# A change to a kernel

A Trainium2 kernel in raw Bass. Each change is traced through the code before it is run; then its result is given, and at the end why.

## The inputs

From the reference program:

~~~python
kernel_name = 'mk_dlrm_tower_d1_rec_r8_466c62'
~~~

The reference program's inputs, by name, type and shape:

~~~text
dense_ctx: float32 [512, 16]
ids: int32 [512, 32]
tbl_0: float32 [125000, 64]
tbl_1: float32 [125000, 64]
tbl_2: float32 [125000, 64]
tbl_3: float32 [1000, 64]
tbl_4: float32 [12500, 64]
tbl_5: float32 [12500, 64]
tbl_6: float32 [1250, 64]
tbl_7: float32 [12500, 64]
tbl_8: float32 [1250, 64]
tbl_9: float32 [1000, 64]
tbl_10: float32 [1000, 64]
tbl_11: float32 [1000, 64]
tbl_12: float32 [12500, 64]
tbl_13: float32 [1250, 64]
tbl_14: float32 [1250, 64]
tbl_15: float32 [1250, 64]
tbl_16: float32 [1000, 64]
tbl_17: float32 [12500, 64]
tbl_18: float32 [12500, 64]
tbl_19: float32 [12500, 64]
tbl_20: float32 [1250, 64]
tbl_21: float32 [1250, 64]
tbl_22: float32 [1250, 64]
tbl_23: float32 [1250, 64]
tbl_24: float32 [1000, 64]
tbl_25: float32 [1250, 64]
tbl_26: float32 [1250, 64]
tbl_27: float32 [1000, 64]
tbl_28: float32 [1000, 64]
tbl_29: float32 [1250, 64]
tbl_30: float32 [1250, 64]
tbl_31: float32 [1250, 64]
W_top1: float32 [208, 512]
b_top1: float32 [512]
W_top2: float32 [512, 256]
b_top2: float32 [256]
W_top3: float32 [256, 1]
L0_rec_w0: float32 [128, 1024]
L0_rec_b0: float32 [128]
L0_rec_w1: float32 [128, 2048]
L0_rec_b1: float32 [128]
~~~

## The kernel

This version passes the check below. Lines that stand in the diff are not repeated here, as marked.

~~~python
from contextlib import ExitStack
import concourse.bass as bass
from concourse import mybir
import numpy as np
F32 = mybir.dt.float32
F32R = mybir.dt.float32r
I32 = mybir.dt.int32
ALU = mybir.AluOpType
ACT = mybir.ActivationFunctionType
AX_X = mybir.AxisListType.X
P = 128
B, F, D = 512, 32, 64
H = 64
NC = B // P
ND = 4
N = ND * P
# ... lines 17 to 46 stand in the diff
    if kind == "hi":
# ... lines 48 to 57 stand in the diff
    while at < 0:
        rel -= 1
        if g + rel < -1:
            return None
        at += len(pairs(g + rel))
    return rel, pairs(g + rel)[at]
def slot(g, name):
    return (sum(len(pairs(i)) for i in range(-1, g)) + pairs(g).index(name)) % SLOTS
class Step:
    def __init__(self, g, reg=None, reg0=0):
        self.g, self.reg, self.reg0 = g, reg, reg0
    def affine(self, value, per_turn):
        return value if self.reg is None else self.reg * per_turn + (value - per_turn * (self.reg0 // 2))
    def count(self, kind, rel=0, name=None):
        g = self.g + rel
        before = sum(len(events(kind, i)) for i in range(-1, g))
        own = events(kind, g)
        value = before + (len(own) if name is None else own.index(name) + 1)
        return self.affine(value, len(events(kind, self.g)) + len(events(kind, self.g + 1)))
    def nth(self, rel=0, per=1, off=0):
        return self.affine(per * (self.g + rel + 1) + off, 2 * per)
def need(eng, sem, value):
    if not isinstance(value, int) or value > 0:
        eng.wait_ge(sem, value)
def steps(eng, body):
    start, end = GA + 4, LAST - 3
    for g in range(start):
        body(Step(g))
    with eng.Fori(start // 2, end // 2) as turn:
        for u in range(2):
            body(Step(start + u, turn, start))
    for g in range(end, G):
        body(Step(g))
def view(t, offset, dims):
# ... lines 92 to 98 stand in the diff
        def sem(name):
            return ctx.enter_context(nc.semaphore(name))
        emb = sb("emb", [P, F, NC, D])
        idx = sb("idx", [P, NC, F], I32)
        wh = sb("wh", [P, T1 + T2, P], F32R)
        wl = sb("wl", [P, T1 + T2, P], F32R)
        wf = sb("wf", [P, 2 * len(WHOLE), P])
# ... lines 106 to 126 stand in the diff
        acc2 = sb("acc2", [P, NC, N])
        wt1a = sb("wt1a", [P, B])
        wt1b = sb("wt1b", [P, B])
        wt1c = sb("wt1c", [16, B])
        wt2 = sb("wt2", [P, 4, 256])
        wt3 = sb("wt3", [P, 2])
        bt1 = sb("bt1", [P, 4])
        bt2 = sb("bt2", [P, 2])
        dense = sb("dense", [P, NC, 16])
        denseT = sb("denseT", [16, B])
        xd_flat = xd[:].rearrange("p a t n -> p (a t n)")
        w0_twice = xd_flat[:, 0:2048]
        w0_ext = xd_flat[:, 2048:4096]
        w1_nat = xd_flat[:, 4096:6144]
        zf_flat = zf[:].rearrange("p a t n -> p (a t n)")
        w1_ext = zf_flat[:, 0:4096]
        sym = zf_flat[:, 4096:4096 + 512]
        sym16 = zf_flat[:, 4608:4608 + 128]
        acc2_flat = acc2[:].rearrange("p c n -> p (c n)")
        w1_rot = acc2_flat
        emb_flat = emb[:].rearrange("p f c d -> p (f c d)")
        zsum = emb_flat[:, 0:1024].rearrange("p (a n) -> p a n", a=2)
# ... lines 149 to 162 stand in the diff
        cin_in = sem("cin_in")
        top_in = sem("top_in")
        gathered = [sem("gathered%d" % c) for c in range(NC)]
        zeroed = sem("zeroed")
        w_doubled = sem("w_doubled")
        w_turned = sem("w_turned")
# ... lines 169 to 179 stand in the diff
        mult = sem("mult")
        hi = sem("hi")
# ... lines 182 to 192 stand in the diff
        dir2_ready = sem("dir2_ready")
        acc1_v, acc1_p = sem("acc1_v"), sem("acc1_p")
        acc2_v, acc2_p = sem("acc2_v"), sem("acc2_p")
        zsum_ready = sem("zsum_ready")
        dense_turned, dense_ready = sem("dense_turned"), sem("dense_ready")
        top_mm, top_act = sem("top_mm"), sem("top_act")
        y_ready, y_out = sem("y_ready"), sem("y_out")
        lo_sem = {"V": lo_v, "P": lo_p}
        lo_kind = {"V": "lo_v", "P": "lo_p"}
        def need_low(eng, st, rel, name):
# ... lines 203 to 217 stand in the diff
            else:
                need(eng, acc1_p, st.nth(rel, off=-GA))
        def need_acc2(eng, st, rel):
            if st.g + rel < GA:
                need(eng, acc2_v, st.nth(rel))
            else:
                need(eng, acc2_p, st.nth(rel, off=-GA))
        def chunk_sum(acc, st, rel):
            if st.reg is None:
                return acc[:, (st.g + rel) // GC, :]
            return acc[:, bass.ds(st.nth(rel - 1) // GC, 1), :].rearrange("p a n -> p (a n)")
        def add_dir2(eng, done, st, rel):
            eng.wait_ge(dir2_ready, st.nth(rel))
            s = chunk_sum(acc2, st, rel)
            if st.g + rel > 0:
                need_acc2(eng, st, rel - 1)
            eng.tensor_tensor(s, s, dir2[:, (st.g + rel) % 2, :], ALU.add).then_inc(done, 1)
        def add_dir1(eng, done, st):
            eng.wait_ge(dir1_ready, st.nth(1))
            s = chunk_sum(acc1, st, 0)
            if st.g > 0:
                need_acc1(eng, st, -1)
            eng.tensor_tensor(s, s, dir1[:], ALU.add).then_inc(done, 2)
        block = ctx.enter_context(nc.Block())
        @block.sync
# ... lines 243 to 249 stand in the diff
            sp.dma_start(bias0[:], b0.rearrange("(p a) -> p a", a=1)).then_inc(consts_in, 16)
            sp.dma_start(bias1[:], b1.rearrange("(p a) -> p a", a=1)).then_inc(consts_in, 16)
            for half in range(2):
                sp.dma_start(wt1a[H * half:H * half + H, :], W_top1[0:H, :]).then_inc(top_in, 16)
            sp.dma_start(wt1b[:], W_top1[H:H + P, :]).then_inc(top_in, 16)
            sp.dma_start(wt1c[:], W_top1[H + P:H + P + 16, :]).then_inc(top_in, 16)
            sp.dma_start(wt2[:], W_top2.rearrange("(k p) n -> p k n", p=P)).then_inc(top_in, 16)
            sp.dma_start(wt3[:], W_top3.rearrange("(k p) n -> p (k n)", p=P), allow_slow_non_contiguous=True).then_inc(top_in, 16)
            sp.dma_start(bt1[:], b_top1.rearrange("(k p) -> p k", p=P), allow_slow_non_contiguous=True).then_inc(top_in, 16)
            sp.dma_start(bt2[:], b_top2.rearrange("(k p) -> p k", p=P), allow_slow_non_contiguous=True).then_inc(top_in, 16)
            sp.dma_start(dense[:], dense_ctx.rearrange("(c p) n -> p c n", p=P)).then_inc(top_in, 16)
# ... lines 261 to 286 stand in the diff
                store_x(Step(k), 0)
                if k < 2:
                    load_x(Step(k), 0)
                if k == 1:
                    load_xe(Step(0), 0)
# ... lines 292 to 301 stand in the diff
            sp.wait_ge(y_out, 16)
        @block.gpsimd
        def _(pool):
            pool.wait_ge(ids_in, 16)
            for c in range(NC):
                for f in range(F):
                    pool.indirect_dma_start(
                        out=emb[:, f, c, :], out_offset=None, in_=tables[f],
                        in_offset=bass.IndirectOffsetOnAxis(ap=idx[:, c, f:f + 1], axis=0),
                    ).then_inc(gathered[c], 16)
            def low(st, rel, name):
                if mode(st.g + rel, name) != "P":
                    return
                s = slot(st.g + rel, name)
                pool.wait_ge(hi, st.count("hi", rel, name))
                pool.tensor_tensor(zl[:, s], zf[:, s], zh[:, s].bitcast(F32), ALU.subtract).then_inc(lo_p, 1)
            def step(st):
                if st.g < GA:
                    return
                for name in pairs(st.g):
                    low(st, 0, name)
                    if name == AFTER["add_dir2"] and st.g > GA:
                        add_dir2(pool, acc2_p, st, -1)
                    if name == AFTER["add_dir1"] and st.g % 2 == 0 and st.g < LAST:
                        add_dir1(pool, acc1_p, st)
            steps(pool, step)
            add_dir2(pool, acc2_p, Step(LAST), 0)
        @block.scalar
        def _(act):
            for b in range(5):
# ... lines 332 to 364 stand in the diff
                s = slot(st.g, name)
                act.wait_ge(mult, st.count("mult", 0, name))
                prev = back(st.g, name, SLOTS)
                if prev is not None:
                    act.wait_ge(used, st.count("used", *prev))
                act.activation(zh[:, s], zf[:, s], ACT.Copy).then_inc(hi, 1)
            def high_s(st):
                act.wait_ge(s_mult, st.nth(1))
                if st.g >= 0:
                    act.wait_ge(y1_ready, st.nth(0))
                act.activation(zS[:], zSf[:], ACT.Copy).then_inc(s_hi, 1)
            def finish_1(st):
                s = (st.g + 1) % 2
# ... lines 378 to 400 stand in the diff
            high_s(start)
            copy_xf(Step(2), 0)
            finish_1(start)
            def step(st):
# ... lines 405 to 414 stand in the diff
                        finish_2(st, -1)
                    if name == AFTER["finish_1"] and st.g < LAST:
# ... lines 417 to 424 stand in the diff
                act.wait_ge(top_mm, m + 1)
                act.activation(act1[:, m], top1[m], ACT.Relu, bias=bt1[:, m:m + 1]).then_inc(top_act, 1)
            for m in range(2):
# ... lines 428 to 437 stand in the diff
                            w0_twice[:, 0:1024].rearrange("p (h a f) -> p h a f", a=1, f=F)
                            .to_broadcast([P, F, 2, F])).then_inc(w_doubled, 1)
            dve.tensor_copy(w1_ext.rearrange("p (h a f) -> p h a f", a=2, f=F),
                            w1_nat.rearrange("p (h a f) -> p h a f", a=1, f=F)
                            .to_broadcast([P, H, 2, F])).then_inc(w_doubled, 1)
            dve.wait_ge(w_doubled, 2)
            straight = view(xd, 2048, [[1, 16], [2 * F + 1, F]])
            crossed = view(xd, 0, [[F, 16], [F + 1, F]])
            dve.tensor_tensor(sym.rearrange("p (r i) -> p r i", i=F), straight, crossed, ALU.add).then_inc(w_doubled, 1)
            dve.wait_ge(w_doubled, 3)
# ... lines 448 to 459 stand in the diff
                dve.tensor_tensor(wl[:, dst].rearrange("p t n -> p (t n)"), banks[b],
                                  wh[:, dst].rearrange("p t n -> p (t n)").bitcast(F32), ALU.subtract).then_inc(w_low, 1)
            dve.wait_ge(w_high, 7)
            dve.tensor_tensor(wS[32:64], wSf[32:64], wS[32:64].bitcast(F32), ALU.subtract).then_inc(s_low, 1)
            dve.tensor_tensor(wS[96:128], wSf[96:128], wS[96:128].bitcast(F32), ALU.subtract).then_inc(s_low, 1)
# ... lines 465 to 475 stand in the diff
                    return
                if mode(st.g + prev[0], prev[1]) == "F":
                    dve.wait_ge(used, st.count("used", *prev))
                else:
# ... lines 480 to 505 stand in the diff
                need_s_low(dve, st, -1)
                dve.tensor_tensor(zSf[:], xd[:, x, T1 + 1, :], xd[:, x, T1, :], ALU.mult).then_inc(s_mult, 1)
            def low(st, rel, name):
                if mode(st.g + rel, name) != "V":
                    return
                s = slot(st.g + rel, name)
# ... lines 512 to 531 stand in the diff
            low(start, 0, "P0")
            products_s(start)
            low(start, 0, "P1")
            low_s(start)
            def step(st):
                for name in pairs(st.g):
                    products(st, name)
                    if name == "P1":
                        products_s(st)
# ... lines 541 to 554 stand in the diff
                        sum_d(1, acc2, 0, NC - 1)
            steps(dve, step)
            for name in pairs(LAST)[-V_LAG:]:
                low(Step(LAST), 0, name)
            sum_d(0, acc1, NC - 1, NC)
# ... lines 560 to 625 stand in the diff
            start = Step(-1)
            layer(start, "P0")
            layer(start, "P1")
            layer_s(start)
            def top_1(m, late):
# ... lines 631 to 655 stand in the diff
                        turn_x(st, 3)
                    if st.g == LAST and name in TOP_AFTER:
                        top_1(TOP_AFTER.index(name), 0)
            steps(pe, step)
            top_1(3, 0)
            for m in range(4):
                top_1(m, 1)
            for m in range(2):
                for k in range(4):
                    if m == 0:
                        pe.wait_ge(top_act, k + 1)
                    mm = pe.matmul(top2[m], wt2[:, k, P * m:P * m + P], act1[:, k], start=k == 0, stop=k == 3)
# ... lines 668 to 674 stand in the diff
def kernel(**inputs):
    import concourse.bacc as _bacc
    from concourse.bass_utils import run_bass_kernel_spmd as _run
    nc = _bacc.Bacc("TRN2", target_bir_lowering=False, num_devices=1)
# ... lines 679 to 691 stand in the diff
~~~

## The check

Each version is built for the chip and then run in the instruction-level simulator with its race detector on. The run must end, and the outputs must be finite and agree with the reference within bounds. A version can fail by a data race, a semaphore race, a deadlock, NaN or inf, wrong values, a read of memory that it has not written, or a refusal by the build. The simulator fills memory that was never written with NaN and refuses most reads of bytes that still belong to an earlier tile.

## Change 1, to the kernel above

~~~diff
--- before.py
+++ after.py
@@ -17,30 +17,29 @@
 G = NC * D // ND
 GC = D // ND
 T1, T2 = 4, 16
-TL = 8
-BAND = 2 * F + 3
+TX = F // 4
 SLOTS = 5
 GA = 4
 P_NAMES = ["P0", "P1"]
 Q_NAMES = ["Q%d" % j for j in range(T2 // 2)]
-FILLED = Q_NAMES[TL // 2:]
+ORDER = Q_NAMES[:2] + P_NAMES + Q_NAMES[2:]
 LAST = G - 1
 MODES = {
-    "A": dict(P0="F", P1="F", S="V", Q0="F", Q1="V", Q2="F", Q3="V", Q4="F", Q5="V", Q6="F", Q7="F"),
-    0: dict(P0="P", P1="V", S="V", Q0="P", Q1="P", Q2="V", Q3="P", Q4="P", Q5="V", Q6="F", Q7="P"),
-    1: dict(P0="F", P1="P", S="V", Q0="P", Q1="P", Q2="V", Q3="P", Q4="V", Q5="P", Q6="P", Q7="F"),
+    "A": dict(Q0="F", Q1="V", P0="F", P1="F", Q2="F", Q3="V", Q4="F", Q5="V", Q6="F", Q7="F"),
+    0: dict(Q0="P", Q1="F", P0="P", P1="V", Q2="P", Q3="F", Q4="P", Q5="V", Q6="F", Q7="P"),
+    1: dict(Q0="P", Q1="V", P0="F", P1="P", Q2="F", Q3="P", Q4="V", Q5="P", Q6="F", Q7="P"),
     "Z": dict(Q0="P", Q1="P", Q2="V", Q3="P", Q4="V", Q5="P", Q6="V", Q7="V"),
 }
 WHOLE = [n for n in P_NAMES + Q_NAMES if any(m.get(n) == "F" for m in MODES.values())]
 V_LAG = 2
-AFTER = dict(turn_x="P0", copy_xf="Q2", copy_xs="Q7", stage_low="P1", finish_1="Q4", finish_2="Q1",
-             add_dir1="Q6", add_dir2="Q2")
+AFTER = dict(stage_x="Q0", turn_x="P0", copy_xf="Q2", finish_1="Q5", finish_2="Q1", add_dir1="Q6", add_dir2="P0")
 TOP_AFTER = ["Q2", "Q5", "Q7"]
-LEAD = 5
 def mode(g, name):
     return "V" if g < 0 else MODES["A" if g < GA else "Z" if g == LAST else g % 2][name]
 def pairs(g):
-    return (P_NAMES if g < LAST else []) + (Q_NAMES if g >= 0 else [])
+    if g < 0:
+        return P_NAMES
+    return ORDER if g < LAST else Q_NAMES
 def events(kind, g):
     if kind in ("mult", "used"):
         return pairs(g)
@@ -48,10 +47,6 @@
         return [n for n in pairs(g) if mode(g, n) != "F"]
     if kind in ("lo_v", "lo_p"):
         return [n for n in pairs(g) if mode(g, n) == kind[-1].upper()]
-    if kind in ("slo_v", "slo_p"):
-        return ["S"] if g < LAST and mode(g, "S") == kind[-1].upper() else []
-    if kind == "fill":
-        return FILLED if g >= 0 else []
     raise ValueError(kind)
 def back(g, name, by):
     at, rel = pairs(g).index(name) - by, 0
@@ -92,7 +87,7 @@
     whole = t[:]
     return bass.AP(tensor=whole.tensor, offset=offset, ap=[list(whole.ap[0])] + [list(d) for d in dims])
 def dlrm_tower(nc, dense_ctx, ids, tables, W_top1, b_top1, W_top2, b_top2, W_top3, w0, b0, w1, b1,
-               eye, band_const, out):
+               eye, out):
     with ExitStack() as ctx:
         def sb(name, shape, dt=F32):
             return ctx.enter_context(nc.sbuf_tensor(name, shape, dt))
@@ -106,21 +101,18 @@
         wSf = sb("wSf", [P, P])
         wS = sb("wS", [P, P], F32R)
         ident = sb("ident", [P, P])
-        bandf = sb("bandf", [P, BAND])
-        spread = sb("spread", [P, T2 - TL, P], F32R)
         bias0 = sb("bias0", [P, 1])
         bias1 = sb("bias1", [P, 1])
         xd = sb("xd", [P, 2, T1 + 2, N])
-        xe = sb("xe", [P, TL - T1, N])
-        xs = sb("xs", [P, 2, N], F32R)
-        xf = sb("xf", [F, N])
-        stage = sb("stage", [P, ND, 3, F])
+        xe = sb("xe", [P, TX - T1, N])
+        stage = sb("stage", [P, ND, F])
+        xf = sb("xf", [P, P])
         zf = sb("zf", [P, SLOTS, 2, N])
         zh = sb("zh", [P, SLOTS, 2, N], F32R)
         zl = sb("zl", [P, SLOTS, 2, N], F32R)
         zSf = sb("zSf", [P, N])
         zS = sb("zS", [P, N], F32R)
-        hid = sb("hid", [P, 2, N])
+        hid = sb("hid", [P, 2, 2, N])
         dir1 = sb("dir1", [P, N])
         dir2 = sb("dir2", [P, 2, N])
         acc1 = sb("acc1", [P, NC, N])
@@ -149,14 +141,13 @@
         act1 = emb_flat[:, 1024:3072].rearrange("p (m n) -> p m n", m=4)
         act2 = emb_flat[:, 3072:4096].rearrange("p (m n) -> p m n", m=2)
         yrow = emb_flat[0:1, 4096:4608]
-        px = ctx.enter_context(nc.psum_tensor("px", [P, 4, N], F32))
-        py1 = ctx.enter_context(nc.psum_tensor("py1", [P, N], F32))
-        py2 = ctx.enter_context(nc.psum_tensor("py2", [P, N], F32))
-        pt = ctx.enter_context(nc.psum_tensor("pt", [P, 2, ND, P], F32))
-        pw = pt[:, 1].rearrange("p a n -> p (a n)")
-        banks = [px[:, 0], px[:, 1], px[:, 2], px[:, 3], pw]
-        top1 = [py1[:], pt[:, 0].rearrange("p a n -> p (a n)"), pw, px[:, 3]]
-        top2 = [px[:, 0], px[:, 1]]
+        py1 = ctx.enter_context(nc.psum_tensor("py1", [P, 2, N], F32))
+        py2 = ctx.enter_context(nc.psum_tensor("py2", [P, 2, N], F32))
+        pt = ctx.enter_context(nc.psum_tensor("pt", [P, 2, N], F32))
+        pm = ctx.enter_context(nc.psum_tensor("pm", [P, 2, N], F32))
+        banks = [py1[:, 0], py1[:, 1], py2[:, 0], py2[:, 1], pm[:, 0]]
+        top1 = [pm[:, 0], pm[:, 1], pt[:, 0], pt[:, 1]]
+        top2 = [py1[:, 0], py1[:, 1]]
         x_dram = nc.dram_tensor("x_dram", [G, 2 * F, N], F32, kind="Internal")
         ids_in = sem("ids_in")
         consts_in = sem("consts_in")
@@ -169,11 +160,9 @@
         w_high = sem("w_high")
         w_low = sem("w_low")
         s_low = sem("s_low")
-        stage_hi = sem("stage_hi")
-        stage_lo = sem("stage_lo")
+        staged = sem("staged")
         turned = sem("turned")
         xf_ready = sem("xf_ready")
-        xs_ready = sem("xs_ready")
         x_stored = sem("x_stored")
         x_loaded = [sem("x_loaded0"), sem("x_loaded1")]
         xe_loaded = sem("xe_loaded")
@@ -182,11 +171,9 @@
         lo_v = sem("lo_v")
         lo_p = sem("lo_p")
         used = sem("used")
-        fill = sem("fill")
         s_mult = sem("s_mult")
         s_hi = sem("s_hi")
-        slo_v = sem("slo_v")
-        slo_p = sem("slo_p")
+        s_lo = sem("s_lo")
         y1_ready = sem("y1_ready")
         hid_ready = sem("hid_ready")
         dir1_ready = sem("dir1_ready")
@@ -203,15 +190,9 @@
             m = mode(st.g + rel, name)
             need(eng, lo_sem[m], st.count(lo_kind[m], rel, name))
         def need_s_low(eng, st, rel):
-            if st.g + rel < -1:
-                return
-            if mode(st.g + rel, "S") == "V":
-                need(eng, slo_v, st.count("slo_v", rel))
-            else:
-                need(eng, slo_p, st.count("slo_p", rel))
-        def pair_tiles(name):
-            t = 2 * int(name[1])
-            return (t, t) if name[0] == "P" else (T1 + t, t)
+            need(eng, s_lo, st.nth(rel + 1))
+        def weight_tile(name):
+            return 2 * int(name[1]) + (0 if name[0] == "P" else T1)
         def need_acc1(eng, st, rel):
             if st.g + rel < GA:
                 need(eng, acc1_v, st.nth(rel))
@@ -243,7 +224,6 @@
         def _(sp):
             sp.dma_start(idx[:], ids.rearrange("(c p) f -> p c f", p=P)).then_inc(ids_in, 16)
             sp.dma_start(ident[:], eye).then_inc(consts_in, 16)
-            sp.dma_start(bandf[:], band_const).then_inc(consts_in, 16)
             sp.dma_start(w0_twice[:, 0:1024], w0).then_inc(cin_in, 16)
             sp.dma_start(w0_twice[:, 1024:2048], w0).then_inc(cin_in, 16)
             sp.dma_start(w1_nat, w1).then_inc(cin_in, 16)
@@ -261,26 +241,27 @@
             def store_x(st, rel):
                 sp.wait_ge(xf_ready, st.nth(rel))
                 for half in range(2):
-                    dst = x_dram[bass.ds(st.nth(rel - 1), 1), F * half:F * half + F, :].rearrange("a f n -> (a f) n")
-                    sp.dma_start(dst, xf[:]).then_inc(x_stored, 16)
+                    dst = x_dram[bass.ds(st.nth(rel - 1), 1), F * half:F * half + 1, :]
+                    sp.dma_start(bass.AP(tensor=dst.tensor, offset=dst.offset, ap=[[P, ND], [N, F], [1, P]]),
+                                 xf[:]).then_inc(x_stored, 16)
             def rows(k, r, dj):
                 src = x_dram[bass.ds(k, 1), r:r + 1, :]
                 return bass.AP(tensor=src.tensor, offset=src.offset, ap=[[dj * N, 4], [N, F], [1, N]])
             def load_x(st, rel):
                 s, k = (st.g + rel) % 2, st.nth(rel - 1)
-                if st.g + rel == 2:
-                    sp.wait_ge(s_mult, 1)
                 sp.wait_ge(x_stored, st.nth(rel, 32))
+                if st.g + rel >= 2:
+                    sp.wait_ge(s_mult, st.nth(rel - 2))
                 sp.dma_start(xd[:, s, T1, :], rows(k, 0, 0)).then_inc(x_loaded[s], 16)
                 sp.dma_start(xd[:, s, T1 + 1, :], rows(k, 16, 0)).then_inc(x_loaded[s], 16)
                 if st.g + rel >= 2:
-                    sp.wait_ge(mult, st.count("mult", rel - 2, "Q1"))
+                    sp.wait_ge(mult, st.count("mult", rel - 2, "Q3"))
                 for t in range(T1):
                     sp.dma_start(xd[:, s, t, :], rows(k, 4 * t, 1)).then_inc(x_loaded[s], 16)
             def load_xe(st, rel):
                 if st.g + rel >= 1:
-                    sp.wait_ge(mult, st.count("mult", rel - 1, "Q3"))
-                for t in range(T1, TL):
+                    sp.wait_ge(mult, st.count("mult", rel - 1, "Q7"))
+                for t in range(T1, TX):
                     sp.dma_start(xe[:, t - T1, :], rows(st.nth(rel - 1), 4 * t, 1)).then_inc(xe_loaded, 16)
             sp.wait_ge(w_turned, 6)
             for k in range(3):
@@ -292,10 +273,10 @@
             def step(st):
                 if st.g + 2 < G:
                     load_x(st, 2)
+                if st.g + 3 < G:
+                    store_x(st, 3)
                 if st.g + 1 < G:
                     load_xe(st, 1)
-                if st.g + 3 < G:
-                    store_x(st, 3)
             steps(sp, step)
             sp.wait_ge(y_ready, 1)
             sp.dma_start(out.rearrange("b a -> a b"), yrow).then_inc(y_out, 16)
@@ -332,33 +313,26 @@
                 act.wait_ge(w_turned, b + 1)
                 dst = slice(4 * b, 4 * b + 4)
                 for name in WHOLE:
-                    t, _ = pair_tiles(name)
+                    t = weight_tile(name)
                     if t // 4 == b:
                         to = 2 * WHOLE.index(name)
                         act.activation(wf[:, to:to + 2].rearrange("p t n -> p (t n)"),
                                        banks[b][:, P * (t % 4):P * (t % 4) + 2 * P], ACT.Copy)
                 act.activation(wh[:, dst].rearrange("p t n -> p (t n)"), banks[b], ACT.Copy).then_inc(w_high, 1)
             act.wait_ge(w_turned, 6)
-            act.activation(wS[:], pt[:, 0, 0], ACT.Copy).then_inc(w_high, 1)
-            act.activation(wSf[:], pt[:, 0, 0], ACT.Copy).then_inc(w_high, 1)
-            act.wait_ge(consts_in, 64)
-            act.wait_ge(zeroed, 1)
+            act.activation(wS[:], pt[:, 0, 0:P], ACT.Copy).then_inc(w_high, 1)
+            act.activation(wSf[:], pt[:, 0, 0:P], ACT.Copy).then_inc(w_high, 1)
+            act.wait_ge(consts_in, 48)
             def stage_x(st, rel):
                 if st.g + rel >= 1:
                     act.wait_ge(turned, st.nth(rel - 1))
                 cols = emb[:].rearrange("p f c d -> p f (c d)")[:, :, bass.ds(st.nth(rel - 1, ND), ND)].rearrange("p f d -> p d f")
-                act.activation(stage[:, :, 2, :], cols, ACT.Copy).then_inc(stage_hi, 1)
-                act.activation(stage[:, :, 0, :].bitcast(F32R), cols, ACT.Copy).then_inc(stage_hi, 1)
+                act.activation(stage[:], cols, ACT.Copy).then_inc(staged, 1)
             def copy_xf(st, rel):
                 act.wait_ge(turned, st.nth(rel))
                 if st.g + rel >= 1:
                     act.wait_ge(x_stored, st.nth(rel - 1, 32))
-                act.activation(xf[:], pt[2 * F:3 * F, (st.g + rel) % 2].rearrange("p a n -> p (a n)"), ACT.Copy).then_inc(xf_ready, 1)
-            def copy_xs(st, rel):
-                if st.g + rel >= 2:
-                    act.wait_ge(fill, st.count("fill", rel - 2))
-                act.activation(xs[0:2 * F, (st.g + rel) % 2], pt[0:2 * F, (st.g + rel) % 2].rearrange("p a n -> p (a n)"),
-                               ACT.Copy).then_inc(xs_ready, 1)
+                act.activation(xf[:], pt[:, (st.g + rel) % 2, 0:P], ACT.Copy).then_inc(xf_ready, 1)
             def high(st, name):
                 if mode(st.g, name) == "F":
                     return
@@ -378,23 +352,26 @@
                 act.wait_ge(y1_ready, st.nth(1))
                 if st.g >= 1:
                     act.wait_ge(mult, st.count("mult", -1, "Q7"))
-                act.activation(hid[0:H, s], py1[0:H], ACT.Relu, bias=bias0[0:H]).then_inc(hid_ready, 1)
-                act.activation(hid[H:P, s], py1[0:H], ACT.Relu, bias=bias0[0:H]).then_inc(hid_ready, 1)
+                y = py1[:, s]
+                act.activation(hid[0:H, s, 0], y[0:H], ACT.Relu, bias=bias0[0:H]).then_inc(hid_ready, 1)
+                act.activation(hid[H:P, s, 0], y[0:H], ACT.Relu, bias=bias0[0:H]).then_inc(hid_ready, 1)
+                act.activation(hid[0:F, s, 1], y[F:H], ACT.Relu, bias=bias0[F:H]).then_inc(hid_ready, 1)
+                act.activation(hid[F:H, s, 1], y[0:F], ACT.Relu, bias=bias0[0:F]).then_inc(hid_ready, 1)
+                act.wait_ge(hid_ready, st.nth(1, 5, -1))
+                act.activation(hid[H:P, s, 1], hid[0:H, s, 1], ACT.Copy).then_inc(hid_ready, 1)
                 if s == 0 and st.g >= 1:
                     need_acc1(act, st, 0)
-                act.activation(dir1[H * s:H * s + H], py1[H:P], ACT.Relu, bias=bias0[H:P]).then_inc(dir1_ready, 1)
+                act.activation(dir1[H * s:H * s + H], y[H:P], ACT.Relu, bias=bias0[H:P]).then_inc(dir1_ready, 1)
             def finish_2(st, rel):
                 act.wait_ge(used, st.count("used", rel, "Q7"))
                 if st.g + rel >= 2:
                     need_acc2(act, st, rel - 2)
-                act.activation(dir2[:, (st.g + rel) % 2], py2[:], ACT.Relu, bias=bias1[:]).then_inc(dir2_ready, 1)
+                act.activation(dir2[:, (st.g + rel) % 2], py2[:, (st.g + rel) % 2], ACT.Relu, bias=bias1[:]).then_inc(dir2_ready, 1)
             act.wait_ge(gathered[0], 16 * F)
-            act.wait_ge(s_low, 3)
             for k in range(3):
                 stage_x(Step(k), 0)
                 if k < 2:
                     copy_xf(Step(k), 0)
-                    copy_xs(Step(k), 0)
             start = Step(-1)
             for name in P_NAMES:
                 high(start, name)
@@ -405,10 +382,10 @@
                 if st.g == GA + 2:
                     for c in range(1, NC):
                         act.wait_ge(gathered[c], 16 * F)
-                if st.g + 3 < G:
-                    stage_x(st, 3)
                 for name in pairs(st.g):
                     high(st, name)
+                    if name == AFTER["stage_x"] and st.g + 3 < G:
+                        stage_x(st, 3)
                     if name == "P1":
                         high_s(st)
                     if name == AFTER["finish_2"] and st.g >= 1:
@@ -417,8 +394,6 @@
                         finish_1(st)
                     if name == AFTER["copy_xf"] and st.g + 3 < G:
                         copy_xf(st, 3)
-                    if name == AFTER["copy_xs"] and st.g + 2 < G:
-                        copy_xs(st, 2)
             steps(act, step)
             finish_2(Step(LAST), 0)
             for m in range(4):
@@ -428,10 +403,9 @@
                 act.wait_ge(top_mm, 4 + m + 1)
                 act.activation(act2[:, m], top2[m], ACT.Relu, bias=bt2[:, m:m + 1]).then_inc(top_act, 1)
             act.wait_ge(top_mm, 7)
-            act.activation(yrow, px[0:1, 2], ACT.Copy).then_inc(y_ready, 1)
+            act.activation(yrow, py2[0:1, 0], ACT.Copy).then_inc(y_ready, 1)
         @block.vector
         def _(dve):
-            dve.memset(xs[2 * F:P].bitcast(F32), 0.0).then_inc(zeroed, 1)
             dve.memset(acc1[:], 0.0).then_inc(zeroed, 1)
             dve.wait_ge(cin_in, 48)
             dve.tensor_copy(w0_ext.rearrange("p (h a f) -> p h a f", a=2, f=F),
@@ -448,12 +422,13 @@
             dve.tensor_copy(sym[:, 0:F], view(xd, 2048, [[2 * F + 1, F]])).then_inc(w_doubled, 1)
             dve.tensor_copy(sym16.rearrange("p (j i) -> p j i", i=F),
                             view(xd, 2048 + 16, [[0, 4], [2 * F + 1, F]])).then_inc(w_doubled, 1)
-            for odd in range(2):
-                dve.tensor_copy(w1_rot[:, 1024 * odd:1024 * odd + 1024].rearrange("p (s u i) -> p s u i", u=2, i=F),
-                                view(zf, odd, [[2, 16], [2 * F * F + 1, 2], [2 * F + 1, F]])).then_inc(w_doubled, 1)
-            dve.wait_ge(consts_in, 64)
-            dve.tensor_copy(spread[:].rearrange("p t (j i) -> p t j i", i=F),
-                            view(bandf, 1, [[4, T2 - TL], [1, 4], [1, F]])).then_inc(w_doubled, 1)
+            for half in range(2):
+                for swap in range(2):
+                    for u in range(2):
+                        group = w1_rot[:, 512 * (2 * half + swap):512 * (2 * half + swap) + 512]
+                        dve.tensor_copy(group.rearrange("p (s u i) -> p s u i", u=2, i=F)[:, :, u],
+                                        view(zf, F * (u ^ swap) * 2 * F + 16 * half + u, [[2, 8], [2 * F + 1, F]])
+                                        ).then_inc(w_doubled, 1)
             for b in range(5):
                 dst = slice(4 * b, 4 * b + 4)
                 dve.wait_ge(w_high, b + 1)
@@ -465,11 +440,7 @@
             dve.wait_ge(top_in, 16 * 9)
             dve.wait_ge(s_low, 2)
             dve.wait_ge(dense_turned, 1)
-            dve.tensor_copy(denseT[:], pt[0:16, 0].rearrange("p a n -> p (a n)")).then_inc(s_low, 1)
-            def stage_low(st, rel):
-                dve.wait_ge(stage_hi, st.nth(rel, 2))
-                dve.tensor_tensor(stage[:, :, 1, :], stage[:, :, 2, :], stage[:, :, 0, :],
-                                  ALU.subtract).then_inc(stage_lo, 1)
+            dve.tensor_copy(denseT[:], pm[0:16, 1]).then_inc(s_low, 1)
             def slot_free(st, name):
                 prev = back(st.g, name, SLOTS)
                 if prev is None:
@@ -480,26 +451,23 @@
                     need_low(dve, st, *prev)
             def products(st, name):
                 s = slot(st.g, name)
-                _, t = pair_tiles(name)
                 slot_free(st, name)
                 if name[0] == "P":
-                    x = (st.g + 1) % 2
+                    x, t = (st.g + 1) % 2, weight_tile(name)
                     if name == "P0":
                         dve.wait_ge(x_loaded[x], st.nth(1, 8 * (T1 + 2), 8 * (T1 + 2) * (1 - x)))
                     left, right = xd[:, x, t:t + 2, :], xd[:, x, T1:T1 + 1, :]
                 else:
+                    k = int(name[1])
+                    t, swap = 2 * (k % 2), k // 2 % 2
                     if name == "Q0":
-                        dve.wait_ge(hid_ready, st.nth(0, 2))
-                    if name in FILLED:
-                        dve.wait_ge(fill, st.count("fill", 0, name))
-                        left = px[:, t % 4:t % 4 + 2, :]
-                    elif t >= T1:
-                        if name == "Q2":
-                            dve.wait_ge(xe_loaded, st.nth(0, 16 * (TL - T1)))
-                        left = xe[:, t - T1:t - T1 + 2, :]
-                    else:
-                        left = xd[:, st.g % 2, t:t + 2, :]
-                    right = hid[:, st.g % 2:st.g % 2 + 1, :]
+                        dve.wait_ge(hid_ready, st.nth(0, 5, -3))
+                    if name == "Q2":
+                        dve.wait_ge(hid_ready, st.nth(0, 5))
+                    if name == "Q4":
+                        dve.wait_ge(xe_loaded, st.nth(0, 16 * (TX - T1)))
+                    left = xe[:, t:t + 2, :] if k >= 4 else xd[:, st.g % 2, t:t + 2, :]
+                    right = hid[:, st.g % 2, swap:swap + 1, :]
                 dve.tensor_tensor(zf[:, s], left, right.to_broadcast([P, 2, N]), ALU.mult).then_inc(mult, 1)
             def products_s(st):
                 x = (st.g + 1) % 2
@@ -512,20 +480,17 @@
                 dve.wait_ge(hi, st.count("hi", rel, name))
                 dve.tensor_tensor(zl[:, s], zf[:, s], zh[:, s].bitcast(F32), ALU.subtract).then_inc(lo_v, 1)
             def low_s(st):
-                if mode(st.g, "S") == "V":
-                    dve.wait_ge(s_hi, st.nth(1))
-                    dve.tensor_tensor(zS[H:P], zSf[H:P], zS[H:P].bitcast(F32), ALU.subtract).then_inc(slo_v, 1)
+                dve.wait_ge(s_hi, st.nth(1))
+                dve.tensor_tensor(zS[H:P], zSf[H:P], zS[H:P].bitcast(F32), ALU.subtract).then_inc(s_lo, 1)
             def sum_d(a, acc, c0, c1):
                 chunks_done = c1 * GC - GA
                 dve.wait_ge((acc1_p, acc2_p)[a], chunks_done)
                 dve.tensor_reduce(zsum[:, a, P * c0:P * c1].rearrange("p (c b) -> p c b", b=P),
                                   acc[:, c0:c1].rearrange("p c (d b) -> p c b d", d=ND),
                                   AX_X, ALU.add).then_inc(zsum_ready, 1)
-            for k in range(3):
-                stage_low(Step(k), 0)
             dve.wait_ge(w_turned, 6)
             dve.memset(acc2[:], 0.0).then_inc(zeroed, 1)
-            dve.wait_ge(zeroed, 3)
+            dve.wait_ge(zeroed, 2)
             start = Step(-1)
             products(start, "P0")
             products(start, "P1")
@@ -541,14 +506,14 @@
                     behind = back(st.g, name, V_LAG)
                     if behind is not None and st.g + behind[0] >= 0:
                         low(st, *behind)
-                    if name == "Q0" and st.g < LAST:
+                    if name == "Q2" and st.g < LAST:
                         low_s(st)
-                    if name == AFTER["stage_low"] and st.g + 3 < G:
-                        stage_low(st, 3)
                     if name == AFTER["add_dir2"] and 1 <= st.g <= GA:
                         add_dir2(dve, acc2_v, st, -1)
                     if name == AFTER["add_dir1"] and st.g % 2 == 0 and st.g < GA:
                         add_dir1(dve, acc1_v, st)
+                    if name == "Q5" and st.g == LAST - 2:
+                        dve.wait_ge(turned, G)
                     if name == "Q5" and st.g == LAST - 2:
                         sum_d(0, acc1, 0, NC - 1)
                     if name == "Q5" and st.g == LAST - 1:
@@ -560,66 +525,50 @@
             sum_d(1, acc2, NC - 1, NC)
         @block.tensor
         def _(pe):
-            pe.wait_ge(consts_in, 64)
-            pe.wait_ge(w_doubled, 8)
+            pe.wait_ge(consts_in, 48)
+            pe.wait_ge(w_doubled, 5 + 8)
             for t in range(T1 + T2):
                 src = sym[:, P * t:P * t + P] if t < T1 else w1_rot[:, P * (t - T1):P * (t - T1) + P]
                 tr = pe.transpose(banks[t // 4][:, P * (t % 4):P * (t % 4) + P], src, ident[:])
                 if t % 4 == 3:
                     tr.then_inc(w_turned, 1)
-            pe.transpose(pt[:, 0, 0], sym16, ident[:]).then_inc(w_turned, 1)
+            pe.transpose(pt[:, 0, 0:P], sym16, ident[:]).then_inc(w_turned, 1)
             pe.wait_ge(top_in, 16 * 9)
-            pe.wait_ge(s_low, 2)
             for c in range(NC):
-                tr = pe.transpose(pt[0:16, 0, c], dense[:, c, :], ident[:])
+                tr = pe.transpose(pm[0:16, 1, P * c:P * c + P], dense[:, c, :], ident[:])
             tr.then_inc(dense_turned, 1)
             def turn_x(st, rel):
-                pe.wait_ge(stage_lo, st.nth(rel))
+                pe.wait_ge(staged, st.nth(rel))
                 if st.g + rel >= 2:
-                    pe.wait_ge(xs_ready, st.nth(rel - 2))
-                for d in range(ND):
-                    tr = pe.transpose(pt[0:3 * F, (st.g + rel) % 2, d], stage[:, d].rearrange("p a f -> p (a f)"), ident[:])
-                tr.then_inc(turned, 1)
-            def fill_x(st, name):
-                _, t = pair_tiles(name)
-                if name == FILLED[0]:
-                    pe.wait_ge(xs_ready, st.nth(0))
-                if name in FILLED[:2]:
-                    if st.g >= 1:
-                        pe.wait_ge(mult, st.count("mult", -1, FILLED[FILLED.index(name) - 2]))
-                else:
-                    pe.wait_ge(mult, st.count("mult", 0, FILLED[FILLED.index(name) - 2]))
-                for h in range(2):
-                    mm = pe.matmul(px[:, (t + h) % 4, :], spread[:, t + h - TL], xs[:, st.g % 2],
-                                   start=True, stop=True)
-                mm.then_inc(fill, 1)
+                    pe.wait_ge(xf_ready, st.nth(rel - 2))
+                pe.transpose(pt[:, (st.g + rel) % 2, 0:P], stage[:].rearrange("p d f -> p (d f)"),
+                             ident[:]).then_inc(turned, 1)
             def layer(st, name):
                 s = slot(st.g, name)
-                w, _ = pair_tiles(name)
-                bank = py1 if name[0] == "P" else py2
+                w = weight_tile(name)
+                bank = py1[:, (st.g + 1) % 2] if name[0] == "P" else py2[:, st.g % 2]
                 first, last = name in ("P0", "Q0"), name == "Q7"
-                if name == "P0" and st.g >= 0:
-                    pe.wait_ge(dir1_ready, st.nth(0))
-                if name == "Q0" and st.g >= 1:
-                    pe.wait_ge(dir2_ready, st.nth(-1))
+                if name == "P0" and st.g >= 1:
+                    pe.wait_ge(dir1_ready, st.nth(-1))
+                if name == "Q0" and st.g >= 2:
+                    pe.wait_ge(dir2_ready, st.nth(-2))
                 if mode(st.g, name) == "F":
                     pe.wait_ge(mult, st.count("mult", 0, name))
                     for h in range(2):
-                        mm = pe.matmul(bank[:], wf[:, 2 * WHOLE.index(name) + h], zf[:, s, h], start=first and h == 0, stop=last and h == 1)
+                        mm = pe.matmul(bank, wf[:, 2 * WHOLE.index(name) + h], zf[:, s, h], start=first and h == 0, stop=last and h == 1)
                 else:
                     pe.wait_ge(hi, st.count("hi", 0, name))
                     for h in range(2):
-                        pe.matmul(bank[:], wh[:, w + h], zh[:, s, h], start=first and h == 0, stop=False)
-                        pe.matmul(bank[:], wl[:, w + h], zh[:, s, h], start=False, stop=False)
+                        pe.matmul(bank, wh[:, w + h], zh[:, s, h], start=first and h == 0, stop=False)
+                        pe.matmul(bank, wl[:, w + h], zh[:, s, h], start=False, stop=False)
                     need_low(pe, st, 0, name)
                     for h in range(2):
-                        mm = pe.matmul(bank[:], wh[:, w + h], zl[:, s, h], start=False, stop=last and h == 1)
+                        mm = pe.matmul(bank, wh[:, w + h], zl[:, s, h], start=False, stop=last and h == 1)
                 mm.then_inc(used, 1)
             def layer_s(st):
                 need_s_low(pe, st, 0)
-                pe.matmul(py1[:], wS[:], zS[:], start=False, stop=True).then_inc(y1_ready, 1)
-            pe.wait_ge(zeroed, 2)
-            pe.wait_ge(s_low, 3)
+                pe.matmul(py1[:, (st.g + 1) % 2], wS[:], zS[:], start=False, stop=True).then_inc(y1_ready, 1)
+            pe.wait_ge(s_low, 2)
             pe.wait_ge(w_low, 5)
             for k in range(3):
                 turn_x(Step(k), 0)
@@ -631,25 +580,15 @@
                 samples, cols = (slice(0, P * (NC - 1)), slice(P * (NC - 1), B))[late], slice(P * m, P * m + P)
                 if m == 0:
                     pe.wait_ge(zsum_ready, 2 * late + 2)
-                    pe.wait_ge(dir1_ready, G)
+                    pe.wait_ge(xf_ready, G)
                 pe.matmul(top1[m][:, samples], wt1c[:, cols], denseT[:, samples], start=True, stop=False)
                 pe.matmul(top1[m][:, samples], wt1a[:, cols], zsum[:, 0, samples], start=False, stop=False)
                 mm = pe.matmul(top1[m][:, samples], wt1b[:, cols], zsum[:, 1, samples], start=False, stop=True)
                 if late:
                     mm.then_inc(top_mm, 1)
             def step(st):
-                names = pairs(st.g)
-                order = (P_NAMES + Q_NAMES)
-                for name in order:
-                    at = order.index(name) + LEAD
-                    if name == "P0":
-                        for early in order[:at + 1]:
-                            if early in FILLED:
-                                fill_x(st, early)
-                    elif at < len(order) and order[at] in FILLED:
-                        fill_x(st, order[at])
-                    if name in names:
-                        layer(st, name)
+                for name in pairs(st.g):
+                    layer(st, name)
                     if name == "P1" and st.g < LAST:
                         layer_s(st)
                     if name == AFTER["turn_x"] and st.g + 3 < G:
@@ -668,7 +607,7 @@
                 mm.then_inc(top_mm, 1)
             for k in range(2):
                 pe.wait_ge(top_act, 4 + k + 1)
-                mm = pe.matmul(px[0:1, 2], wt3[:, k:k + 1], act2[:, k], start=k == 0, stop=k == 1)
+                mm = pe.matmul(py2[0:1, 0], wt3[:, k:k + 1], act2[:, k], start=k == 0, stop=k == 1)
             mm.then_inc(top_mm, 1)
 _SMALL = ["W_top1", "b_top1", "W_top2", "b_top2", "W_top3", "L0_rec_w0", "L0_rec_b0", "L0_rec_w1", "L0_rec_b1"]
 _INS = ["dense_ctx", "ids"] + ["tbl_%d" % f for f in range(F)] + _SMALL
@@ -679,13 +618,11 @@
     arrays, args = {}, {}
     given = {name: np.ascontiguousarray(inputs[name]) for name in _INS}
     given["eye"] = np.eye(P, dtype=np.float32)
-    row, col = np.arange(P)[:, None], np.arange(BAND)[None, :]
-    given["band"] = ((row < 2 * F) & (row % F == col % F)).astype(np.float32)
     for name, a in given.items():
         arrays["in_" + name] = a
         args[name] = nc.dram_tensor("in_" + name, a.shape, mybir.dt.from_np(a.dtype), kind="ExternalInput").ap()
     out = nc.dram_tensor("out_0", (B, 1), F32, kind="ExternalOutput").ap()
     dlrm_tower(nc, args["dense_ctx"], args["ids"], [args["tbl_%d" % f] for f in range(F)],
-               *[args[name] for name in _SMALL], args["eye"], args["band"], out)
+               *[args[name] for name in _SMALL], args["eye"], out)
     r = _run(nc, [arrays], core_ids=[0])
     return r.results[0]["out_0"]
~~~

### Trace

1. Hunks in order.
- Constants: `TX = 8`; `ORDER` puts Q0, Q1 before P0, P1; new `MODES`; new `AFTER` (`add_dir2="P0"`, `stage_x="Q0"`, `finish_1="Q5"`); `pairs` returns `ORDER` below `LAST` and `Q_NAMES` at `LAST`.
- `events`: kinds slo and fill go.
- Buffers: `bandf`, `spread`, `xs` go; `xf` is [P,P], `stage` [P,4,32], `hid` [P,2,2,N].
- PSUM: `py1`, `py2`, `pt`, `pm`, two banks each.
- Semaphores: `staged`, `s_lo` replace several.
- SP: `store_x` with a hand-built DRAM AP, new waits in `load_x`, `load_xe`, new step order.
- ACT: staging, `copy_xf`, five `hid_ready` increments per step.
- DVE: `w1_rot` in eight copies, `products`, `low_s`, `sum_d` guard.
- PE: banks, waits, `turn_x`, no fills.

2. Space. PSUM: 4 tensors x 2 banks = 8 banks, exactly all. SBUF: `hid` adds 4096 B; `WHOLE` goes from 7 to 9 names, adding 2048 B of `wf`. Removed: `spread` 4096, `xs` 4096, `xf` 1536, `stage` 1024, `bandf` 268. It shrinks.

3. Weights. `w_doubled`: 5 increments, then 8 from the three loops, and PE waits `5 + 8`. `w1_ext` is laid out as h*64 + column. The view offset gives h = 32*(u^swap)+i and f = 16*half+u+2s+i, whose largest column is 16+1+14+31 = 62, inside 64. A group is four tiles. Q_k uses rotation tiles 2k, 2k+1, so half = k//4, swap = k//2%2, x tile 4*half + 2*(k%2). `products` picks exactly `xe` for k >= 4 and `hid[..., swap]`. The swapped hid needs h = 32..63 on partitions 0..31, which `hid[0:F, s, 1]` from `y[F:H]` writes. Values agree.

4. x path. The transpose of `stage` "p (d f)" puts d*32+f on partitions; the store AP `[[P, ND],[N, F],[1, P]]` writes row f, columns d*128+b, for both halves. 16384 elements each side. Bank reuse of `pt`: `turn_x` for k waits `xf_ready` >= k-1, the copy of k-2. `stage` reuse: `stage_x` waits `turned` for k-1. `xf` reuse: `copy_xf` waits 32*k on `x_stored`, and store k cannot be issued before `xf_ready`, so no later DMA can fill the count. Closed.

5. Loads. `load_x` at step g writes `xd[g%2]`. Readers of T1 and T1+1 there are P0, P1 and `products_s` of step g-1; `s_mult` >= g+1 is that `products_s`, with DVE a strict FIFO (the Trainium skill, VectorE and tensor engine queue notes). Tiles 0..3 are read up to Q3 of step g, and the wait is on Q3. `load_xe` waits Q7 of step g; Q4 waits 64*(g+1). The parity counts of `x_loaded`: k=0 gives 96, k=1 gives 96, k=2 gives 192, matching six DMAs per load.

6. `hid_ready`. At Step(-1) the copy waits 5*1-1 = 4, after four increments. Q0 at g=0 waits 2, Q2 waits 5. Reuse: `finish_1` at g waits `mult` for Q7 of g-1, the last reader of `hid[(g+1)%2]`. Closed.

7. Banks of the layers. P0 at g writes `py1[(g+1)%2]`, last used for k=g-1; `dir1_ready` >= g covers it. Q0 at g writes `py2[g%2]`; `dir2_ready` >= g-1 covers k=g-2. At the start, `w_low` >= 5 closes the DVE reads of the weight banks, and `s_low` >= 2 follows `w_high` >= 7 for `pt`. The dense transposes use `pm` bank 1, which nothing else holds then. Is `denseT` ordered before `top_1`, with the `s_low` 3 wait gone? `zsum_ready` comes from a later DVE instruction, so yes.

8. Slots. `pairs(-1)` has 2, other steps 10, so slots stay fixed in the loop. DVE at index n waits on index n-5, and lows lag by 2, so PE's needs at n require only products n+2, which wait on n-3. No cycle. `low_s` after Q2 feeds `layer_s`; Q2's product waits only on the previous Q7's slot. Closed.

9. `add_dir1`: AFTER is Q6, on even g below `LAST`. `finish_1` after Q5 supplies `dir1_ready` g+2. At odd g ACT needs acc1 count g+1, made at g-1. For g=5 that is `acc1_p` >= 2, from the Pool add at g=4. Closed.

10. `add_dir2`: does every k in 0..63 still get its add? The Pool lines are `for name in pairs(st.g):` and `if name == AFTER["add_dir2"] and st.g > GA: add_dir2(pool, acc2_p, st, -1)`. DVE takes g=1..4, adding k=0..3 on `acc2_v`, with P0 present in `ORDER`. Pool takes g=5 (k=4), g=6 (k=5), a middle trip g=30 (k=29), up to g=62 (k=61). At g=63, `pairs(63)` returns `Q_NAMES`, because `ORDER if g < LAST else Q_NAMES`. "P0" is not in it, so the add for k=62 is never issued. The earlier anchor "Q2" was in the last step's list.

11. Consequence. `acc2_p` receives 61-4+1 = 58 increments in `steps`. Then Pool runs `add_dir2(pool, acc2_p, Step(LAST), 0)`. It waits `dir2_ready` >= 64, then, as `st.g + rel > 0`, `need_acc2(eng, st, -1)`: 62 >= GA, so `acc2_p` >= `nth(-1, off=-GA)` = 63-4 = 59. Only Pool raises `acc2_p`, and its next increment lies behind this wait. The count stays 58.

12. Do others reach the end? ACT's `finish_2(Step(LAST), 0)` needs acc2 for k=61: `acc2_p` >= 62-4 = 58, met. So `dir2_ready` reaches 64 and Pool stops at the second wait. DVE's last `sum_d(1, acc2, NC - 1, NC)` waits `acc2_p` >= 64-4 = 60, also never met; PE then waits for `zsum_ready` 4, and SP for `y_ready`.

13. Remaining places. The `turned` >= G wait before `sum_d` at g=61 is met by PE at g=60 (k=63, after P0) and guards `zsum` over `emb`. `stage_x` and `turn_x` anchor on Q0 and P0 only for g+3 < G, where both exist. `top_1` waits `xf_ready` 64, met at g=60.

14. Weighing. No race or illegal operand was found in the printed lines. The missing add at the last step is certain on every schedule and leaves Pool waiting on its own semaphore: 59 asked, 58 given. The forecast is a hang near the end of the run.

Verdict before the run: it deadlocks (chance of passing: 3 in 100).

### Result

The version deadlocked.

~~~text
DeadlockException: Deadlock detected!
simulate(): machine quiescent with 14 timeline(s) still parked — deadlock:
  Core 0: PL waits for an instruction of its own.
  The program has branches, so an instruction said to be still to come may never run.
  Core 0: PL is stuck at I-1005 (TensorTensor, kernel.py:215): acc2_p (Sem136) is 58 and must be >= 59. PL I-1005 (TensorTensor, kernel.py:215) would add 1, but PL is stuck at it.
  Core 0: PE is stuck at I-3369 (EventSemaphore, just before kernel.py:584): zsum_ready (Sem137) is 3 and must
~~~

## Trying a fix

Steps 10 and 11 found this fault: `acc2_p` stands at 58 against 59 at the Pool TensorTensor, and PE's `zsum_ready` of 3, its bound cut, follows. The `add_dir2` anchor must be in both `ORDER` and `Q_NAMES`; "Q1" is the nearest to "P0" and already carries `finish_2`.

~~~diff
--- before.py
+++ after.py
@@ -33,5 +33,5 @@
 WHOLE = [n for n in P_NAMES + Q_NAMES if any(m.get(n) == "F" for m in MODES.values())]
 V_LAG = 2
-AFTER = dict(stage_x="Q0", turn_x="P0", copy_xf="Q2", finish_1="Q5", finish_2="Q1", add_dir1="Q6", add_dir2="P0")
+AFTER = dict(stage_x="Q0", turn_x="P0", copy_xf="Q2", finish_1="Q5", finish_2="Q1", add_dir1="Q6", add_dir2="Q1")
 TOP_AFTER = ["Q2", "Q5", "Q7"]
 def mode(g, name):
~~~

Step 63 now adds k=62, so `acc2_p` reaches 59, the closing add makes it 60, and the last `sum_d` can pass. On DVE the wait now follows the low of the previous step's Q7, which is all that `finish_2` needs, so no cycle forms. No buffer or space changes. The remaining risk is a fault in the top layers, hidden until now by the hang. Chance of passing: 88 in 100.

The patched version passed the check.

The run confirms that the last step's add was the one missing and that no further fault hid behind the hang in the simulator; the patched version was not run on a chip. The patch cures the fault and gives up only the anchor "P0", one name later in `ORDER`. The forecast's "the low of the previous step's Q7, which is all that `finish_2` needs" is false: DVE's adds follow steps 0 to 3, where `MODES["A"]` has `Q7="F"`, so no such low is issued. There `finish_2` needs `used` of that Q7, which PE raises after the Q7 product, and DVE issues that product before the wait; so no cycle forms all the same.

## Why change 1 failed

Work hooked to a name is issued only in steps whose list holds that name, and a wait must be met by increments that do not themselves depend on its being passed. An engine that alone raises a count cannot be freed by the increment behind its own wait. This follows from the code's own counting. Before the change "Q2" stood in the list of each step from 0 to `LAST`. A chip would hang too (not run): the Trainium skill's page on debugging hangs lists an unsatisfiable semaphore wait as a cause.

The trace in hindsight. The forecast of the trace was right. Steps 10 and 11 decided it, and step 12 foresaw PE waiting on `zsum_ready`.

Step 8 has two false phrases. "other steps 10" misses g=63, where `pairs` returns 8 names. "Q2's product waits only on the previous Q7's slot" omits `dve.wait_ge(hid_ready, st.nth(0, 5))`, which asks for 5(g+1), supplied by `finish_1` of step g-1. Neither touches the finding.

The patched version's pass settles the doubts about races, staging, loads and PSUM banks for the simulator only.

To carry over. When work is hooked to a name in a step's list and the change alters the anchor or the list, check that the anchor exists in the first and last steps too, and compare the increments issued with the final wait.
